# A change to a kernel

A Trainium2 kernel in raw Bass. Each change is traced through the code before it is run; then its result is given, and at the end why.

## The inputs

From the reference program:

~~~python
kernel_name = 'mk_gnn_resnorm_d4_gnn_r8_49c298'
~~~

The reference program's inputs, by name, type and shape:

~~~text
x: float32 [12500, 32]
src: int32 [412500]
dst: int32 [412500]
edge_attr_32: float32 [412500, 32]
edge_weight: float32 [412500]
L1_gnn_eps: float32 [5]
L1_gnn_W1: float32 [5, 32, 32]
L1_gnn_b1: float32 [5, 32]
L1_gnn_W2: float32 [5, 32, 32]
L1_gnn_b2: float32 [5, 32]
L2_gnn_weight: float32 [32, 32]
L3_gnn_w_src: float32 [32]
L3_gnn_w_tgt: float32 [32]
L3_gnn_gate_bias: float32 [1]
~~~

## The kernel

This version passes the check below. Parts that the changes do not touch are left out, as marked.

~~~python
from contextlib import ExitStack
import concourse.bass as bass
from concourse import mybir
F32 = mybir.dt.float32
BF16 = mybir.dt.bfloat16
F8 = mybir.dt.float8e4
I32 = mybir.dt.int32
ALU = mybir.AluOpType
ACT = mybir.ActivationFunctionType
X = mybir.AxisListType.X
P = 128
D = 32
G = 62
EC = P * G
HB = 98
NP = HB * P
BG = 14
# ... lines 18 to 21 left out
REC = D + 1
WIN = 256
YA = D + 1
# ... lines 25 to 32 left out
WHOLE = (P - 1) // 16 * 16
# ... lines 34 to 36 left out
        self.turn, self.slot = turn, slot
# ... lines 38 to 41 left out
        self.turn, self.place = turn, place
# ... lines 43 to 52 left out
        self.hs = slice(self.h0, self.h0 + self.n)
        self.across = slice(self.h0 * P, (self.h0 + self.n) * P)
    def ahead(self, k):
        past, place = divmod(self.place + k, self.per_turn)
# ... lines 57 to 64 left out
def build_program(nc, x, src, dst, edge_attr, edge_weight, eps, w1, b1, w2, b2, w_lin, w_src, w_tgt,
                  gate_bias, out):
    N = x.shape[0]
    E = src.shape[0]
    L = eps.shape[0]
    NCH = -(-E // EC)
# ... lines 71 to 76 left out
    NT = NP + 2 * P
    QUADS = E // (QUAD * TILE)
    TILES = QUAD * QUADS
    REST = N - (P - 1) * HB
# ... lines 81 to 86 left out
    w_dram = nc.dram_tensor("slot_weight", (NCH, P, HB), F32, kind="Internal").ap()
    x2p_dram = nc.dram_tensor("x2_parts", (NT, 3 * D), BF16, kind="Internal").ap()
# ... lines 89 to 92 left out
    with ExitStack() as ctx:
        def sb(name, shape, dt=F32, scope=ctx):
# ... lines 95 to 97 left out
        banks = ctx.enter_context(nc.psum_tensor("banks", [P, 8, BANK], F32))
        ident = sb("ident", [P, P])
        ident_bf = sb("ident_bf", [P, P], BF16)
        ones = sb("ones", [P, P])
        stack = sb("stack", [P, D])
# ... lines 103 to 106 left out
        eps_col = sb("eps_col", [P, 1])
# ... lines 108 to 110 left out
        xs = sb("xs", [P, HB, D])
        lodl = sb("lodl", [P, NCH, 2 * HB], BF16)
        stat = sb("stat", [P, HB])
# ... lines 114 to 126 left out
        earlier = sb("earlier", [P, G, P], BF16, sort)
# ... lines 128 to 151 left out
        before = sb("before", [P, 2, 31, HB, 2], BF16, sort)
# ... lines 153 to 156 left out
        parts = sb("parts", [P, HB, 3, D], BF16, mid)
        agg = sb("agg", [P, NT], F32, mid)
# ... lines 159 to 170 left out
        agg3 = sb("agg3", [P, NT], F32, late)
        w_all = sb("w_all", [P, NCH, HB], F32, late)
        parts3 = sb("parts3", [P, HB, 3, YA], BF16, late)
# ... lines 174 to 187 left out
        dis = sb("dis", [P, HB], F32, late)
# ... lines 189 to 232 left out
        rooms = (room01, room01, room23, room23)
        grid = banks[:, :, :].rearrange("p c n -> p (c n)")[:, 0:HB * D].rearrange("p (b f) -> p b f", f=D)
# ... lines 235 to 238 left out
        far_p = far(5, WIN, 1)
# ... lines 240 to 245 stand in the diff
            sem("lows_made"), sem("lows_turned"), sem("base_made"), sem("base_spread"))
# ... lines 247 to 265 left out
        added = {q: sem(f"added{q}") for q in (0, 1, 3)}
# ... lines 267 to 276 left out
        weights_in, pass_kept = sem("weights_in"), hot_t_made[3]
        turned = {q: sem(f"turned{q}") for q in (0, 1, 3)}
        params_cleared = {q: sem(f"params_cleared{q}") for q in (1, 2)}
        params_in = {q: sem(f"params_in{q}") for q in (1, 2)}
        tabled = sem("tabled")
        inner_made = {q: sem(f"inner_made{q}") for q in (1, 2)}
        inner_turned = {q: sem(f"inner_turned{q}") for q in (1, 2)}
        inner_copied = {q: sem(f"inner_copied{q}") for q in (1, 2)}
        hidden, rectified = sem("hidden"), sem("rectified")
        projected = {q: sem(f"projected{q}") for q in (1, 2)}
        evacuated = {q: sem(f"evacuated{q}") for q in (1, 2)}
        centred = [sem(f"centred{q}") for q in range(4)]
        rooted = [sem(f"rooted{q}") for q in range(4)]
        ready = [sem(f"ready{q}") for q in range(4)]
        stored = [sem(f"stored{q}") for q in range(4)]
# ... lines 292 to 313 left out
        def chunks(eng, first=0):
# ... lines 315 to 350 left out
        def node_view(table, cols):
            return table[0:NP, cols].rearrange("(l h) f -> l h f", h=HB)
# ... lines 353 to 357 left out
        def _(sp):
# ... lines 359 to 424 left out
            def load_params(layer):
                room = rooms[layer]
                if layer == 1:
                    sp.wait_ge(params_cleared[1], 2)
                    for q in range(4):
                        d = slice(q * D, (q + 1) * D)
                        sp.dma_start(room.w1_row[d, d], w1[last_layer, :, :]).then_inc(params_in[1], 16)
                        sp.dma_start(room.w2_row[d, d], w2[last_layer, :, :]).then_inc(params_in[1], 16)
                        sp.dma_start(room.b1_col[d, :], b1[last_layer, :].rearrange("(n a) -> n a", a=1)
                                     ).then_inc(params_in[1], 16)
                    sp.dma_start(room.b2_all, b2[last_layer:last_layer + 1, :].to_broadcast([P, D])
                                 ).then_inc(params_in[1], 16)
                    sp.dma_start(room.scale, row(eps)[:, last_layer:last_layer + 1].to_broadcast([P, 1])
                                 ).then_inc(params_in[1], 16)
                if layer == 2:
                    sp.wait_ge(params_cleared[2], 1)
                    for q in range(4):
                        d = slice(q * D, (q + 1) * D)
                        sp.dma_start(room.wt[d, 0, d], w_lin).then_inc(params_in[2], 16)
                    sp.dma_start(room.vec_src, row(w_src).to_broadcast([P, D])).then_inc(params_in[2], 16)
# ... lines 445 to 457 stand in the diff
                             .rearrange("c h r -> c (h r)").to_broadcast([P, BG * P])
# ... lines 459 to 462 left out
            def load_far(blk):
                sp.dma_start(dl_bc[:, blk.across],
# ... lines 465 to 476 left out
            def load_chunk(chunk, par):
                base = window_base(sp, chunk + 1)
                with nc.allow_non_contiguous_dma(reason="rows of four"):
                    sp.dma_start(b_win[:, par, :, :], bp_dram[bass.ds(base, WIN), :].rearrange(
                        "(a p) f -> p a f", p=P)).then_inc(chunk_in[1][par], 16)
            def fast():
# ... lines 483 to 491 stand in the diff
                first = Block(0, 0)
                for k in range(RING):
                    load_window(nth(k))
                for k in range(BPC):
                    load_dl(nth(k))
                for blk, more in by_pass():
# ... lines 498 to 500 left out
                    if more >= RING:
# ... lines 502 to 508 stand in the diff
                sp.wait_ge(near_out, 16 * BLOCKS)
# ... lines 510 to 537 left out
            def general():
                for layer in range(4):
                    sp.dma_start(z_dram.rearrange("(p a) q -> p a q", p=P),
                                 zeros[:, 0:REC].unsqueeze(1).to_broadcast([P, NT // P, REC])).then_inc(z_zeroed, 16)
                    load_tiles(layer)
                    sp.wait_ge(tiles_done, layer + 1)
                    sp.dma_start(rooms[layer].hs, node_view(z_dram, slice(0, D))).then_inc(z_back, 16)
                    if layer == 2:
                        with nc.allow_non_contiguous_dma(reason="one word per node"):
                            sp.dma_start(deg[:, :].unsqueeze(2), node_view(z_dram, slice(D, D + 1))
# ... lines 548 to 554 stand in the diff
                    if layer == 2:
                        sp.dma_start(node_view(y_dram, slice(0, D)), room23.hs).then_inc(stored[2], 16)
                        with nc.allow_non_contiguous_dma(reason="one word per node"):
                            sp.dma_start(node_view(y_dram, slice(D, D + 1)), room23.a.unsqueeze(2)
                                         ).then_inc(stored[2], 16)
                            sp.dma_start(node_view(y_dram, slice(D + 1, D + 2)), room23.b.unsqueeze(2)
                                         ).then_inc(stored[2], 16)
                        sp.wait_ge(stored[2], 48)
# ... lines 563 to 565 left out
        def _(pool):
            pool.memset(ident[:, :], 0.0).then_inc(made, 1)
# ... lines 568 to 611 left out
            def fast():
# ... lines 613 to 618 left out
            def general():
# ... lines 620 to 623 left out
                for layer in range(4):
                    table = general_tables[layer]
                    cols = table.shape[1]
                    half, past = layer // 2, 16 * QUADS * (layer % 2)
                    if layer:
                        pool.wait_ge(stored[layer - 1], 48 if layer == 3 else 16)
                    pool.wait_ge(z_zeroed, 16 * (layer + 1))
                    with pool.Fori(0, QUADS) as t:
                        wait_alone(pool, ends_in[layer], 32 * t + 32)
                        for j in range(QUAD):
# ... lines 634 to 644 left out
                            pool.indirect_dma_start(
                                out=z_dram, out_offset=bass.IndirectOffsetOnAxis(ap=gen.target, axis=0),
                                in_=gen.totals, in_offset=None, compute_op=ALU.add).then_inc(tile_out[half][j], 16)
                            wait_alone(pool, tile_out[half][j], 16 * t + (past + 16))
# ... lines 649 to 656 stand in the diff
            v.memset(src_n[96:P, NCH - 1, :], 1 << 21)
            dve.drain().then_inc(cleared, 1)
            v.memset(zeros[:, :], 0.0)
            v.memset(xs[:, :, :], 0.0)
            dve.drain().then_inc(cleared, 1)
            v.memset(eps_col[:, :], EPS)
            v.memset(windows[:, :], NP)
# ... lines 664 to 759 left out
            def split(parts_of, rest):
                for q in range(3):
                    v.tensor_copy(parts_of(q), rest)
                    dve.drain()
# ... lines 764 to 793 stand in the diff
                    v.tensor_scalar(dis[:, :], deg[:, :], 1.0, None, ALU.max)
                    dve.drain().then_inc(deg_made, 1)
                    dve.sem_inc(inner_made[2], 1)
                    dve.wait_ge(deg_rooted, 1)
# ... lines 798 to 860 stand in the diff
                ids = lodl[:, bass.ds(blk.chunk, 1), HB + blk.h0:HB + blk.h0 + blk.n].rearrange(
                    "p c (a t) -> p (c a) t", t=2)
                steps = iota_d[:, :, :] if q == 3 else far_d
                v.tensor_tensor(hot[:, blk.slot, 0:half], ids.unsqueeze(2).to_broadcast([P, half, WIN, 2]),
                                steps.unsqueeze(1).to_broadcast([P, half, WIN, 2]), ALU.is_equal
                                ).then_inc(hot_d_made[q], 1)
            def make_hot_t(q, blk):
# ... lines 868 to 872 left out
                v.tensor_tensor(by_two(hot_t[:, blk.slot, 0:blk.n * P]), by_two(lo_bc[:, blk.across]),
                                far_p.to_broadcast([P, blk.n * P // 2, 2]), ALU.is_equal).then_inc(hot_t_made[q], 1)
# ... lines 875 to 987 left out
            def sum_gated():
# ... lines 989 to 1023 left out
                dve.drain().then_inc(added[3], 1)
            def fast():
# ... lines 1026 to 1029 left out
                v.tensor_copy(room01.hs, xs[:, :, :])
                v.memset(agg[:, :], 0.0)
                dve.drain()
# ... lines 1033 to 1045 stand in the diff
                    dve.wait_ge(rows_out[slot], 16 * (TURNS + 1))
# ... lines 1047 to 1050 left out
                for layer in range(4):
                    half, past = layer // 2, 16 * QUADS * (layer % 2)
                    key = 0 if layer == 2 else 1
                    with dve.Fori(0, QUADS) as t:
                        for j in range(QUAD):
# ... lines 1056 to 1085 left out
                            if layer == 3:
                                dve.wait_ge(ends_got[j], 16 * t + 16)
                                v.tensor_tensor(gen.logit, gen.got[:, D:D + 1], gen.got2[:, D + 1:D + 2], ALU.add)
                                dve.drain().then_inc(gate_in, 1)
                                dve.wait_ge(gate_out, QUAD * t + (j + 1))
                                v.tensor_scalar(gen.msg[:, 0:D], gen.got[:, 0:D], gen.logit, None, ALU.mult)
                            dve.drain().then_inc(same_made, 1)
                            dve.wait_ge(tile_sum, number + 1)
                            v.tensor_copy(gen.totals, banks[0:TILE, 1, 0:REC])
# ... lines 1095 to 1101 stand in the diff
            s = nc.scalar
# ... lines 1103 to 1129 left out
            def copy_moved(c):
# ... lines 1131 to 1134 left out
                act.wait_ge(rows_out[c.slot], 16 * c.turn + 16)
                s.copy(rows_now[:, c.slot, :], banks[0:HB, 6, 0:2 * P]).then_inc(rows_copied, 1)
# ... lines 1137 to 1141 left out
            for c, last in chunks(act):
                if not last:
                    copy_prefixes(Chunk(c.turn + c.slot, 1 - c.slot))
# ... lines 1145 to 1153 stand in the diff
                def copy_rows(g):
                    act.wait_ge(inner_turned[layer], g + 1)
# ... lines 1156 to 1179 stand in the diff
                              .rearrange("c h r -> c (h r)").to_broadcast([P, blk.n * P])
# ... lines 1181 to 1259 left out
                    make_gate(blk)
# ... lines 1261 to 1276 stand in the diff
                        with act.Fori(0, TILES) as t:
                            act.wait_ge(gate_in, t + 1)
                            s.activation(gen.logit, gen.logit, ACT.Sigmoid).then_inc(gate_out, 1)
                    nodes(layer)
            fast_or_general(act, fast, general)
        @block.tensor
        def _(pe):
# ... lines 1284 to 1290 left out
            t.transpose(banks[0:NCH, 6, P:2 * P], high[:, :], ident[:, :]).then_inc(lows_turned, 1)
# ... lines 1292 to 1297 left out
            def count_before(c):
                pe.wait_ge(hot_h_made, c.number + 1)
                for g in range(G):
                    mm = t.matmul(banks[:, 0, 0:HB], band[:, P - 1 - g:2 * P - 1 - g], group_of(hot_h[:, c.slot], g),
                                  start=(g == 0), stop=(g == G - 1))
                mm.then_inc(grouped, 1)
                for k in range(FILLS):
# ... lines 1305 to 1307 left out
                    for j in range(4 if k < FILLS - 1 else 2):
                        g = 4 * k + j
                        sums = banks[:, 1 + k % 4, j * HB:(j + 1) * HB]
                        t.matmul(sums, below[:, :], group_of(hot_h[:, c.slot], g), start=True, stop=False)
                        mm = t.matmul(sums, earlier[:, g, :], in_group[:, :], start=False, stop=True)
                    mm.then_inc(prefixed, 1)
            def move(c):
                pe.wait_ge(moved_made, c.number + 1)
                for g in range(G):
                    mm = t.matmul(banks[:, 5, 0:2 * HB].rearrange("p (q h) -> p q h", q=2), group_of(hot_r, g),
                                  moved[:, :, g // 2, :, g % 2], start=(g == 0), stop=(g == G - 1))
                mm.then_inc(moved_done, 1)
                pe.wait_ge(lodl_made, c.number + 1)
                pe.wait_ge(rows_copied, c.number + 1)
                for q in (0, 1):
                    mm = t.matmul(banks[0:HB, 6, q * P:(q + 1) * P],
                                  lodl[:, bass.ds(c.number, 1), q * HB:(q + 1) * HB].rearrange("p c h -> p (c h)"),
                                  ident_bf[:, :], start=True, stop=True)
                mm.then_inc(rows_turned, 1)
            count_before(Chunk(0, 0))
            for c, last in chunks(pe):
                if not last:
                    count_before(Chunk(c.turn + c.slot, 1 - c.slot))
                move(c)
            pe.wait_ge(worst_made, 1)
# ... lines 1333 to 1357 stand in the diff
                    if layer == 1:
                        pe.wait_ge(rectified, g + 1)
                    if g >= 4:
# ... lines 1361 to 1384 stand in the diff
                         ).then_inc(summed[q], 2)
            def slots_of(blk, g):
                return slice(g * P, (g + 1) * P)
            def kept_of(blk, g):
                return slice((blk.h0 + g) * P, (blk.h0 + g + 1) * P)
            def sum_block(q, blk, rows, hot):
                pe.wait_ge(hot_d_made[q], blk.number + 1)
                if blk.b == 0:
                    pe.wait_ge(added[q], blk.chunk + 1)
                for g in range(blk.n):
                    mm = t.matmul(banks[0:3 * D, 6 + blk.par, 0:WIN], rows[:, g, :],
                                  hot[:, blk.slot, g // 2, :, g % 2], start=(blk.b == 0 and g == 0),
                                  stop=(blk.b == blk.per_chunk - 1 and g == blk.n - 1))
                mm.then_inc(summed[q], 1)
            def sum_sources():
                def gather(blk):
                    pe.wait_ge(hot_t_made[0], blk.number + 1)
                    for g in range(blk.n):
                        mm = t.matmul(banks[:, 2 * blk.slot + g // 5, 3 * D * (g % 5):3 * D * (g % 5 + 1)],
# ... lines 1404 to 1414 left out
            def sum_edges():
                def gather(blk):
                    pe.wait_ge(hot_t_made[1], blk.number + 1)
                    for g in range(BG):
                        for q in range(3):
                            mm = t.matmul(banks[:, blk.slot, D * g:D * g + D], hot_t[:, blk.slot, slots_of(blk, g)],
# ... lines 1421 to 1474 left out
            def sum_gated():
                def gather(blk):
# ... lines 1477 to 1479 left out
                    for g in range(BG):
# ... lines 1481 to 1484 left out
                        for k in (0, 1):
                            mm = t.matmul(banks[:, blk.third, at + YA:at + 36], hot_far[:, blk.b, k, slots_of(blk, g)],
                                          b_win[:, blk.par, k, 0:3], start=(k == 0), stop=(k == 1))
                    mm.then_inc(gathered[3], 1)
# ... lines 1489 to 1497 left out
            def fast():
# ... lines 1499 to 1517 stand in the diff
                        number = i + TILES * layer
                        pe.wait_ge(keys_made, number + 1)
                        t.matmul(banks[0:TILE, 0, 0:TILE], gen.wide, ident[0:TILE, 0:TILE], start=True, stop=True
                                 ).then_inc(keys_turned, 1)
                        pe.wait_ge(same_made, number + 1)
# ... lines 1523 to 1529 stand in the diff
def kernel(**inputs):
# ... lines 1531 to 1538 left out
        args.append(nc.dram_tensor(name, a.shape, mybir.dt.from_np(a.dtype), kind="ExternalInput").ap())
# ... lines 1540 to 1544 left out
~~~

## The check

Each version is built for the chip and then run in the instruction-level simulator with its race detector on. The run must end, and the outputs must be finite and agree with the reference within bounds. A version can fail by a data race, a semaphore race, a deadlock, NaN or inf, wrong values, a read of memory that it has not written, or a refusal by the build. The simulator fills memory that was never written with NaN and refuses most reads of bytes that still belong to an earlier tile. The race detector takes semaphore waits and drains, with what follows from them, as order. Queue order serves between TensorE's matmuls and transposes, except in the row-tile case below; on another engine it does not order a compute instruction's write after an earlier compute instruction's read, whatever the distance. It also counts as data races, when nothing orders them, two engines on one PSUM bank and 32-partition quadrant, reads included; two matmuls from different row tiles of one tiling mode into one bank and quadrant; and two Pool instructions in which different Q7 cores both read or both write the same 16 partitions, the cores being counted from each operand's start partition. A wait on an engine's compute instruction covers its earlier compute instructions. Most reads of SBUF or PSUM bytes last written under another tensor's name are refused, padding included.

## Change 1, to the kernel above

~~~diff
--- before.py
+++ after.py
@@ -240,6 +240,27 @@
         far_h, far_r = far(7, 0, HB), far(7, HB, P)
         far_lo, far_dl = far(7, HB + P, G // 2), far(7, HB + P + G // 2, G // 2)
         groups = [range(h, min(h + 4, HB)) for h in range(0, HB, 4)]
+        thirds, quarters = ((0, 32), (32, 64), (64, HB)), ((0, 24), (24, 48), (48, 72), (72, HB))
+        pieces = (thirds, quarters, thirds, thirds)
+        def groups_of(layer, k):
+            first, end = pieces[layer][k]
+            return range(first // 4, (end + 3) // 4)
+        def sums_at(layer, k):
+            first, end = pieces[layer][k]
+            if layer != 1:
+                return grid[:, first:end, :]
+            return banks[:, 2 * (k % 2):2 * (k % 2) + 2, :].rearrange("p c n -> p (c n)")[
+                :, 0:(end - first) * D].rearrange("p (b f) -> p b f", f=D)
+        def inner_at(layer, g):
+            if layer == 1:
+                return banks[:, 4, g % 2 * P:g % 2 * P + P]
+            return banks[:, g % 2, 0:P]
+        def hidden_at(g):
+            return banks[:, 5, g % 2 * P:g % 2 * P + P]
+        def projected_at(layer, g):
+            if layer == 1:
+                return banks[:, 6 + g % 2, g % 4 // 2 * P:g % 4 // 2 * P + P]
+            return banks[:, 4 + g % 4, 0:P]
         made, numbered, src_in, dst_in, x_in, cleared = (sem("made"), sem("numbered"), sem("src_in"), sem("dst_in"),
                                                          sem("x_in"), sem("cleared"))
         lows_made, lows_turned, base_made, base_spread = (
@@ -445,13 +466,19 @@
                     sp.dma_start(room.vec_tgt, row(w_tgt).to_broadcast([P, D])).then_inc(params_in[2], 16)
                     sp.dma_start(room.bias, row(gate_bias).to_broadcast([P, 1])).then_inc(params_in[2], 16)
             def store_out():
-                sp.wait_ge(ready[3], 1)
-                for first, end in ((0, WHOLE), (WHOLE, P - 1)):
-                    sp.dma_start(out[first * HB:end * HB, :].rearrange("(l h) f -> l h f", h=HB), xs[first:end, :, :]
-                                 ).then_inc(stored[3], 16)
-                sp.dma_start(out[(P - 1) * HB:N, :].rearrange("(l h) f -> l h f", h=REST), xs[P - 1:P, 0:REST, :]
-                             ).then_inc(stored[3], 16)
-                sp.wait_ge(stored[3], 48)
+                stores = 0
+                for k, (a, b) in enumerate(pieces[3]):
+                    sp.wait_ge(ready[3], k + 1)
+                    for first, end in ((0, WHOLE), (WHOLE, P - 1)):
+                        sp.dma_start(out[first * HB:end * HB, :].rearrange("(l h) f -> l h f", h=HB)[:, a:b, :],
+                                     xs[first:end, a:b, :]).then_inc(stored[3], 16)
+                        stores += 16
+                    if a < REST:
+                        end = min(b, REST)
+                        sp.dma_start(out[(P - 1) * HB + a:(P - 1) * HB + end, :].rearrange("(l h) f -> l h f", h=end - a),
+                                     xs[P - 1:P, a:end, :]).then_inc(stored[3], 16)
+                        stores += 16
+                sp.wait_ge(stored[3], stores)
             def load_dl(blk):
                 sp.dma_start(dl_bc[:, room_of(blk)],
                              row_dram[blk.chunk:blk.chunk + 1, 1, blk.h0:blk.h0 + BG, :]
@@ -483,9 +510,9 @@
                 load_params(1)
                 for slot in (0, 1):
                     sp.wait_ge(w_out[slot], 16 * (TURNS + 1))
-                sp.wait_ge(turned[1], 1)
+                sp.wait_ge(turned[1], len(pieces[1]))
                 sp.dma_start(w_all[:, :, :], w_dram.rearrange("c p h -> p c h")).then_inc(weights_in, 16)
-                sp.wait_ge(ready[1], 1)
+                sp.wait_ge(ready[1], len(pieces[1]))
                 sp.dma_start(node_view(x2p_dram, slice(0, 3 * D)), parts[:, :, :, :].rearrange("p h q f -> p h (q f)")
                              ).then_inc(stored[1], 16)
                 sp.wait_ge(stored[1], 16)
@@ -502,7 +529,7 @@
                         load_window(nth(blk.number + RING))
                     store_far(blk)
                 load_params(2)
-                sp.wait_ge(ready[2], 1)
+                sp.wait_ge(ready[2], len(pieces[2]))
                 with nc.allow_non_contiguous_dma(reason="rows of four"):
                     sp.dma_start(node_view(bp_dram, slice(0, 4)), room23.b_parts).then_inc(stored[2], 16)
                 sp.wait_ge(stored[2], 16)
@@ -548,7 +575,7 @@
                                          ).then_inc(z_back, 16)
                     load_params(layer)
                     if layer < 3:
-                        sp.wait_ge(ready[layer], 1)
+                        sp.wait_ge(ready[layer], len(pieces[layer]))
                     if layer < 2:
                         sp.dma_start(node_view(t_dram, slice(0, D)), xs[:, :, :]).then_inc(stored[layer], 16)
                         sp.wait_ge(stored[layer], 16)
@@ -649,8 +676,8 @@
                         pool.sem_inc(quads_done, 1)
                     pool.sem_inc(tiles_done, 1)
             fast_or_general(pool, fast, general)
-        across = lambda v: v.unsqueeze(2).to_broadcast([P, HB, D])
-        along = lambda v: v.unsqueeze(1).to_broadcast([P, HB, D])
+        across = lambda v: v.unsqueeze(2).to_broadcast([P, v.shape[1], D])
+        along = lambda v, n: v.unsqueeze(1).to_broadcast([P, n, D])
         @block.vector
         def _(dve):
             v = nc.vector
@@ -764,30 +791,93 @@
                     if q < 2:
                         v.tensor_tensor(rest, rest, parts_of(q), ALU.subtract)
                         dve.drain()
-            def nodes(layer, sums, fast):
-                room = rooms[layer]
+            def nodes(layer, fast):
+                room, cuts = rooms[layer], pieces[layer]
+                def sums_of(k):
+                    if not fast:
+                        return room.hs[:, cuts[k][0]:cuts[k][1], :]
+                    dve.wait_ge(turned[layer], k + 1)
+                    return sums_at(layer, k)
+                def centre(k):
+                    a, b = cuts[k]
+                    rows, temp, means = xs[:, a:b, :], room.tmp[:, a:b, :], stat[:, a:b]
+                    dve.drain()
+                    v.tensor_reduce(means, rows, X, ALU.add)
+                    dve.drain()
+                    v.tensor_scalar(means, means, 1.0 / D, None, ALU.mult)
+                    dve.drain()
+                    v.tensor_tensor(rows, rows, across(means), ALU.subtract)
+                    dve.drain()
+                    v.tensor_tensor(temp, rows, rows, ALU.mult)
+                    dve.drain()
+                    v.tensor_reduce(means, temp, X, ALU.add).then_inc(centred[layer], 1)
+                def scale(k):
+                    a, b = cuts[k]
+                    rows, roots = xs[:, a:b, :], stat[:, a:b]
+                    dve.wait_ge(rooted[layer], k + 1)
+                    v.reciprocal(roots, roots)
+                    dve.drain()
+                    v.tensor_tensor(rows, rows, across(roots), ALU.mult)
+                    dve.drain()
+                    if layer < 2 and fast:
+                        v.tensor_copy(room.hs[:, a:b, :], rows)
+                        dve.drain()
+                        split(lambda q: parts[:, a:b, q, :], room.hs[:, a:b, :])
+                    if layer == 2:
+                        temp = room.tmp[:, a:b, :]
+                        if k == 0:
+                            dve.wait_ge(params_in[2], 16 * 7)
+                        v.tensor_tensor(temp, rows, along(room.vec_src, b - a), ALU.mult)
+                        dve.drain()
+                        v.tensor_reduce(room.a[:, a:b], temp, X, ALU.add)
+                        dve.drain()
+                        v.tensor_tensor(temp, rows, along(room.vec_tgt, b - a), ALU.mult)
+                        v.tensor_tensor(room.hs[:, a:b, :], rows, across(dis[:, a:b]), ALU.mult)
+                        dve.drain()
+                        v.tensor_reduce(room.b[:, a:b], temp, X, ALU.add)
+                        if fast:
+                            split(lambda q: parts3[:, a:b, q, 0:D], room.hs[:, a:b, :])
+                        if k == len(cuts) - 1:
+                            dve.drain()
+                            v.tensor_scalar(room.b, room.b, room.bias, None, ALU.add)
+                            dve.drain()
+                            if fast:
+                                v.tensor_copy(room.b_left, room.b)
+                                v.memset(room.b_parts, 0.0)
+                                dve.drain()
+                                split(lambda q: parts3[:, :, q, D], room.a)
+                                split(lambda q: room.b_parts[:, :, q], room.b_left)
+                    dve.drain().then_inc(ready[layer], 1)
+                def add_inner(k):
+                    a, b = cuts[k]
+                    v.scalar_tensor_tensor(out=room.hs[:, a:b, :], in0=xs[:, a:b, :], scalar=room.scale, in1=sums_of(k),
+                                           op0=ALU.mult, op1=ALU.add)
+                    dve.drain().then_inc(inner_made[1], 1)
                 if layer == 1:
                     v.memset(room.w1_row, 0.0).then_inc(params_cleared[1], 1)
                     v.memset(room.w2_row, 0.0).then_inc(params_cleared[1], 1)
                     dve.wait_ge(tabled, 1)
                     v.tensor_copy(room.wt.rearrange("f a g -> f (a g)"), banks[:, 7, 0:2 * P]).then_inc(tabled, 1)
                     v.tensor_scalar(room.scale, room.scale, 1.0, None, ALU.add)
-                    if fast:
-                        dve.wait_ge(turned[1], 1)
                     dve.drain()
-                    v.scalar_tensor_tensor(out=room.hs, in0=xs[:, :, :], scalar=room.scale, in1=sums,
-                                           op0=ALU.mult, op1=ALU.add)
-                    dve.drain().then_inc(inner_made[1], 1)
-                    for g, blocks in enumerate(groups):
-                        dve.wait_ge(projected[1], g + 1)
-                        n = len(blocks)
-                        v.tensor_tensor(room.hs[:, blocks[0]:blocks[0] + n, :],
-                                        room.b2_all.unsqueeze(1).to_broadcast([P, n, D]),
-                                        banks[:, 4 + g % 4, 0:n * D].rearrange("p (b f) -> p b f", f=D), ALU.add
-                                        ).then_inc(evacuated[1], 1)
-                    dve.drain()
-                    v.scalar_tensor_tensor(out=xs[:, :, :], in0=room.hs, scalar=0.0, in1=xs[:, :, :],
-                                           op0=ALU.max, op1=ALU.add)
+                    add_inner(0)
+                    add_inner(1)
+                    for k, (a, b) in enumerate(cuts):
+                        for g in groups_of(1, k):
+                            dve.wait_ge(projected[1], g + 1)
+                            blocks = groups[g]
+                            n = len(blocks)
+                            v.tensor_tensor(room.hs[:, blocks[0]:blocks[0] + n, :],
+                                            room.b2_all.unsqueeze(1).to_broadcast([P, n, D]),
+                                            projected_at(1, g)[:, 0:n * D].rearrange("p (b f) -> p b f", f=D), ALU.add
+                                            ).then_inc(evacuated[1], 1)
+                        dve.drain()
+                        v.scalar_tensor_tensor(out=xs[:, a:b, :], in0=room.hs[:, a:b, :], scalar=0.0,
+                                               in1=xs[:, a:b, :], op0=ALU.max, op1=ALU.add)
+                        centre(k)
+                        scale(k)
+                        if k + 2 < len(cuts):
+                            add_inner(k + 2)
                 if layer == 2:
                     v.memset(room.wt, 0.0).then_inc(params_cleared[2], 1)
                     v.tensor_scalar(stat[:, :], deg[:, :], 1.0, None, ALU.min)
@@ -798,63 +888,31 @@
                     v.reciprocal(dis[:, :], dis[:, :])
                     dve.drain()
                     v.tensor_tensor(dis[:, :], dis[:, :], stat[:, :], ALU.mult)
-                    for g, blocks in enumerate(groups):
-                        dve.wait_ge(projected[2], g + 1)
-                        rows = xs[:, blocks[0]:blocks[-1] + 1, :]
-                        v.tensor_tensor(rows, rows, banks[:, 4 + g % 4, 0:len(blocks) * D].rearrange(
-                            "p (b f) -> p b f", f=D), ALU.add).then_inc(evacuated[2], 1)
-                if layer == 3:
-                    if fast:
-                        dve.wait_ge(turned[3], 1)
-                    v.tensor_tensor(room.hs, across(dis[:, :]), sums, ALU.mult)
                     dve.drain()
-                    v.tensor_tensor(xs[:, :, :], xs[:, :, :], room.hs, ALU.add)
-                if layer == 0:
-                    if fast:
-                        dve.wait_ge(turned[0], 1)
-                    v.tensor_tensor(xs[:, :, :], xs[:, :, :], sums, ALU.add)
-                dve.drain()
-                v.tensor_reduce(stat[:, :], xs[:, :, :], X, ALU.add)
-                dve.drain()
-                v.tensor_scalar(stat[:, :], stat[:, :], 1.0 / D, None, ALU.mult)
-                dve.drain()
-                v.tensor_tensor(xs[:, :, :], xs[:, :, :], across(stat[:, :]), ALU.subtract)
-                dve.drain()
-                v.tensor_tensor(room.tmp, xs[:, :, :], xs[:, :, :], ALU.mult)
-                dve.drain()
-                v.tensor_reduce(stat[:, :], room.tmp, X, ALU.add).then_inc(centred[layer], 1)
-                dve.wait_ge(rooted[layer], 1)
-                v.reciprocal(stat[:, :], stat[:, :])
-                dve.drain()
-                v.tensor_tensor(xs[:, :, :], xs[:, :, :], across(stat[:, :]), ALU.mult)
-                dve.drain()
-                if layer < 2 and fast:
-                    v.tensor_copy(room.hs, xs[:, :, :])
-                    if layer == 0:
-                        v.memset(agg[:, :], 0.0)
-                    dve.drain()
-                    split(lambda q: parts[:, :, q, :], room.hs)
-                if layer == 2:
-                    dve.wait_ge(params_in[2], 16 * 7)
-                    v.tensor_tensor(room.tmp, xs[:, :, :], along(room.vec_src), ALU.mult)
-                    dve.drain()
-                    v.tensor_reduce(room.a, room.tmp, X, ALU.add)
-                    dve.drain()
-                    v.tensor_tensor(room.tmp, xs[:, :, :], along(room.vec_tgt), ALU.mult)
-                    v.tensor_tensor(room.hs, xs[:, :, :], across(dis[:, :]), ALU.mult)
-                    dve.drain()
-                    v.tensor_reduce(room.b, room.tmp, X, ALU.add)
-                    dve.drain()
-                    v.tensor_scalar(room.b, room.b, room.bias, None, ALU.add)
-                    dve.drain()
-                    if fast:
-                        v.tensor_copy(room.b_left, room.b)
-                        v.memset(room.b_parts, 0.0)
-                        dve.drain()
-                        split(lambda q: parts3[:, :, q, 0:D], room.hs)
-                        split(lambda q: parts3[:, :, q, D], room.a)
-                        split(lambda q: room.b_parts[:, :, q], room.b_left)
-                dve.drain().then_inc(ready[layer], 1)
+                    for k in range(len(cuts)):
+                        for g in groups_of(2, k):
+                            dve.wait_ge(projected[2], g + 1)
+                            rows = xs[:, groups[g][0]:groups[g][-1] + 1, :]
+                            v.tensor_tensor(rows, rows, projected_at(2, g)[:, 0:len(groups[g]) * D].rearrange(
+                                "p (b f) -> p b f", f=D), ALU.add).then_inc(evacuated[2], 1)
+                        centre(k)
+                        if k:
+                            scale(k - 1)
+                    scale(len(cuts) - 1)
+                if layer in (0, 3):
+                    for k, (a, b) in enumerate(cuts):
+                        sums = sums_of(k)
+                        if layer == 3:
+                            v.tensor_tensor(room.hs[:, a:b, :], across(dis[:, a:b]), sums, ALU.mult)
+                            dve.drain()
+                            sums = room.hs[:, a:b, :]
+                        v.tensor_tensor(xs[:, a:b, :], xs[:, a:b, :], sums, ALU.add)
+                        centre(k)
+                        if layer == 0 and fast and k == len(cuts) - 1:
+                            v.memset(agg[:, :], 0.0)
+                        if k:
+                            scale(k - 1)
+                    scale(len(cuts) - 1)
             def make_hot_d(q, blk, hot):
                 dve.wait_ge(summed[q], blk.number + 1)
                 half = blk.n // 2
@@ -1033,13 +1091,13 @@
                 split(lambda q: parts[:, :, q, :], room01.hs)
                 dve.drain().then_inc(parts_made, 1)
                 sum_sources()
-                nodes(0, grid, True)
+                nodes(0, True)
                 sum_edges()
-                nodes(1, grid, True)
+                nodes(1, True)
                 sum_targets()
-                nodes(2, rooms[2].hs, True)
+                nodes(2, True)
                 sum_gated()
-                nodes(3, grid, True)
+                nodes(3, True)
             def general():
                 dve.wait_ge(moved_done, NCH + 1)
                 for slot in (0, 1):
@@ -1095,7 +1153,7 @@
                             dve.drain().then_inc(totals_made, 1)
                     back += 32 if layer == 2 else 16
                     dve.wait_ge(z_back, back)
-                    nodes(layer, rooms[layer].hs, False)
+                    nodes(layer, False)
             fast_or_general(dve, fast, general)
         @block.scalar
         def _(act):
@@ -1145,9 +1203,10 @@
                 copy_moved(c)
             for slot in (0, 1):
                 act.wait_ge(rows_out[slot], 16 * (TURNS + 1))
-            def root(layer):
-                act.wait_ge(centred[layer], 1)
-                s.activation(stat[:, :], stat[:, :], ACT.Sqrt, bias=eps_col[:, :], scale=1.0 / D
+            def root(layer, k):
+                a, b = pieces[layer][k]
+                act.wait_ge(centred[layer], k + 1)
+                s.activation(stat[:, a:b], stat[:, a:b], ACT.Sqrt, bias=eps_col[:, :], scale=1.0 / D
                              ).then_inc(rooted[layer], 1)
             def nodes(layer):
                 room = rooms[layer]
@@ -1156,24 +1215,33 @@
                     if layer == 2 and g >= 2:
                         act.wait_ge(projected[2], g - 1)
                     m = len(groups[g]) * D
-                    s.copy(room.inner[0:m, g % 2, :], banks[0:m, g % 2, 0:P]).then_inc(inner_copied[layer], 1)
+                    s.copy(room.inner[0:m, g % 2, :], inner_at(layer, g)[0:m, :]).then_inc(inner_copied[layer], 1)
                 if layer == 2:
                     act.wait_ge(deg_made, 1)
                     s.activation(dis[:, :], dis[:, :], ACT.Sqrt).then_inc(deg_rooted, 1)
-                    for g in range(len(groups)):
-                        copy_rows(g)
+                    for k in range(len(pieces[2])):
+                        for g in groups_of(2, k):
+                            copy_rows(g)
+                        if k:
+                            root(2, k - 1)
+                    root(2, len(pieces[2]) - 1)
                 if layer == 1:
-                    copy_rows(0)
-                    for g in range(len(groups)):
-                        if g + 1 < len(groups):
-                            copy_rows(g + 1)
-                        act.wait_ge(hidden, g + 1)
-                        if g >= 2:
-                            act.wait_ge(projected[1], g - 1)
-                        m = len(groups[g]) * D
-                        s.activation(room.inner2[0:m, g % 2, :], banks[0:m, 2 + g % 2, 0:P], ACT.Relu,
-                                     bias=room.b1_col[0:m, :]).then_inc(rectified, 1)
-                root(layer)
+                    for k in range(len(pieces[1])):
+                        some = groups_of(1, k)
+                        copy_rows(some[0])
+                        for g in some:
+                            if g + 1 in some:
+                                copy_rows(g + 1)
+                            act.wait_ge(hidden, g + 1)
+                            if g >= 2:
+                                act.wait_ge(projected[1], g - 1)
+                            m = len(groups[g]) * D
+                            s.activation(room.inner2[0:m, g % 2, :], hidden_at(g)[0:m, :], ACT.Relu,
+                                         bias=room.b1_col[0:m, :]).then_inc(rectified, 1)
+                        root(1, k)
+                if layer in (0, 3):
+                    for k in range(len(pieces[layer])):
+                        root(layer, k)
             def load_lo(blk):
                 act.dma_start(lo_bc[:, blk.across],
                               row_dram[bass.ds(blk.chunk, 1), 0, blk.hs, :]
@@ -1261,16 +1329,16 @@
             def fast():
                 act.wait_ge(parts_made, 1)
                 sum_sources()
-                root(0)
-                act.wait_ge(ready[0], 1)
+                nodes(0)
+                act.wait_ge(ready[0], len(pieces[0]))
                 sum_edges()
                 nodes(1)
-                act.wait_ge(ready[1], 1)
+                act.wait_ge(ready[1], len(pieces[1]))
                 sum_targets()
                 nodes(2)
-                act.wait_ge(ready[2], 1)
+                act.wait_ge(ready[2], len(pieces[2]))
                 sum_gated()
-                root(3)
+                nodes(3)
             def general():
                 for layer in range(4):
                     if layer == 3:
@@ -1333,25 +1401,22 @@
             t.matmul(banks[0:1, 7, BANK - 1:BANK], worst[:, 0:1], ones[:, 0:1], start=True, stop=False)
             t.matmul(banks[0:1, 7, BANK - 1:BANK], spread[:, 0:1], ones[0:NCH, 0:1], start=False, stop=True
                      ).then_inc(worst_summed, 1)
-            def turn_sums(q, table):
+            def turn_sums(q, table, k):
+                first, end = pieces[q][k]
+                by_block = table[:, 0:NP].rearrange("k (l h) -> k h l", h=HB)
+                place = sums_at(q, k)
+                for h in range(first, end):
+                    mm = t.matmul(place[:, h - first, :], by_block[:, h, :], stack[:, :], start=True, stop=True)
+                mm.then_inc(turned[q], 1)
+            def turn_all(q, table):
                 pe.wait_ge(added[q], NCH + 3)
-                by_block = table[:, 0:NP].rearrange("k (l h) -> k h l", h=HB)
-                for h in range(HB):
-                    mm = t.matmul(grid[:, h, :], by_block[:, h, :], stack[:, :], start=True, stop=True)
-                mm.then_inc(turned[q], 1)
-            def nodes(layer):
+                for k in range(len(pieces[q])):
+                    turn_sums(q, table, k)
+            def nodes(layer, fast):
                 room = rooms[layer]
-                if layer == 1:
-                    pe.wait_ge(params_in[1], 16 * 14)
-                    t.transpose(banks[:, 7, 0:P], room.w1_row, ident[:, :])
-                    t.transpose(banks[:, 7, P:2 * P], room.w2_row, ident[:, :]).then_inc(tabled, 1)
-                    pe.wait_ge(tabled, 2)
-                else:
-                    pe.wait_ge(params_in[2], 16 * 7)
-                pe.wait_ge(inner_made[layer], 1)
                 def turn(g):
                     blocks = groups[g]
-                    t.transpose(banks[0:len(blocks) * D, g % 2, 0:P],
+                    t.transpose(inner_at(layer, g)[0:len(blocks) * D, :],
                                 room.hs[:, blocks[0]:blocks[-1] + 1, :].rearrange("p b f -> p (b f)"),
                                 ident[:, :]).then_inc(inner_turned[layer], 1)
                 def project(g):
@@ -1361,24 +1426,44 @@
                         pe.wait_ge(evacuated[layer], g - 3)
                     rows = room.inner2 if layer == 1 else room.inner
                     m = len(groups[g]) * D
-                    t.matmul(banks[:, 4 + g % 4, 0:m], rows[0:m, g % 2, :],
+                    t.matmul(projected_at(layer, g)[:, 0:m], rows[0:m, g % 2, :],
                              room.wt[0:m, 1 if layer == 1 else 0, 0:m], start=True, stop=True
                              ).then_inc(projected[layer], 1)
-                turn(0)
-                for g in range(len(groups)):
-                    if g + 1 < len(groups):
-                        turn(g + 1)
-                    pe.wait_ge(inner_copied[layer], g + 1)
-                    if layer == 1:
-                        m = len(groups[g]) * D
-                        t.matmul(banks[0:m, 2 + g % 2, 0:P], room.wt[0:m, 0, 0:m], room.inner[0:m, g % 2, :],
-                                 start=True, stop=True).then_inc(hidden, 1)
-                        if g >= 1:
-                            project(g - 1)
-                    else:
+                if layer == 1:
+                    if fast:
+                        pe.wait_ge(added[1], NCH + 3)
+                        turn_sums(1, agg, 0)
+                    pe.wait_ge(params_in[1], 16 * 14)
+                    t.transpose(banks[:, 7, 0:P], room.w1_row, ident[:, :])
+                    t.transpose(banks[:, 7, P:2 * P], room.w2_row, ident[:, :]).then_inc(tabled, 1)
+                    if fast:
+                        turn_sums(1, agg, 1)
+                    pe.wait_ge(tabled, 2)
+                    for k in range(len(pieces[1])):
+                        some = groups_of(1, k)
+                        pe.wait_ge(inner_made[1], k + 1)
+                        turn(some[0])
+                        for g in some:
+                            if g + 1 in some:
+                                turn(g + 1)
+                            pe.wait_ge(inner_copied[1], g + 1)
+                            m = len(groups[g]) * D
+                            t.matmul(hidden_at(g)[0:m, :], room.wt[0:m, 0, 0:m], room.inner[0:m, g % 2, :],
+                                     start=True, stop=True).then_inc(hidden, 1)
+                            if g > some[0]:
+                                project(g - 1)
+                        project(some[-1])
+                        if fast and k + 2 < len(pieces[1]):
+                            turn_sums(1, agg, k + 2)
+                else:
+                    pe.wait_ge(params_in[2], 16 * 7)
+                    pe.wait_ge(inner_made[2], 1)
+                    turn(0)
+                    for g in range(len(groups)):
+                        if g + 1 < len(groups):
+                            turn(g + 1)
+                        pe.wait_ge(inner_copied[2], g + 1)
                         project(g)
-                if layer == 1:
-                    project(len(groups) - 1)
             null = zeros[:, :].bitcast(BF16)
             def start_sums(q):
                 t.matmul(banks[0:3 * D, 7, 0:WIN], null[0:1, 0:3 * D], null[0:1, 0:WIN], start=True, stop=True
@@ -1499,19 +1584,18 @@
                 pe.wait_ge(parts_made, 1)
                 start_sums(0)
                 sum_sources()
-                turn_sums(0, agg)
-                pe.wait_ge(ready[0], 1)
+                turn_all(0, agg)
+                pe.wait_ge(ready[0], len(pieces[0]))
                 start_sums(1)
                 sum_edges()
-                turn_sums(1, agg)
-                nodes(1)
-                pe.wait_ge(ready[1], 1)
+                nodes(1, True)
+                pe.wait_ge(ready[1], len(pieces[1]))
                 sum_targets()
-                nodes(2)
-                pe.wait_ge(ready[2], 1)
+                nodes(2, True)
+                pe.wait_ge(ready[2], len(pieces[2]))
                 start_sums(3)
                 sum_gated()
-                turn_sums(3, agg3)
+                turn_all(3, agg3)
             def general():
                 for layer in range(4):
                     with pe.Fori(0, TILES) as i:
@@ -1523,7 +1607,7 @@
                         t.matmul(banks[0:TILE, 1, 0:REC], gen.same, gen.msg, start=True, stop=True
                                  ).then_inc(tile_sum, 1)
                     if layer in (1, 2):
-                        nodes(layer)
+                        nodes(layer, False)
             fast_or_general(pe, fast, general)
 _INS = ["x", "src", "dst", "edge_attr_32", "edge_weight", "L1_gnn_eps", "L1_gnn_W1", "L1_gnn_b1",
         "L1_gnn_W2", "L1_gnn_b2", "L2_gnn_weight", "L3_gnn_w_src", "L3_gnn_w_tgt", "L3_gnn_gate_bias"]
~~~

### Trace

1. The diff, hunk by hunk.
 - Hunk 1: adds `pieces`, `groups_of`, `sums_at` (layer 1: banks 0-1 or 2-3), `inner_at` (layer 1: bank 4, halves by `g % 2`), `hidden_at` (bank 5, halves), `projected_at` (layer 1: banks 6-7).
 - Hunk 2: `store_out` stores per piece; `ready[3]`, `stored[3]`.
 - Hunks 3-5: SP waits on `turned[1]` and `ready[...]` become `len(pieces[...])`.
 - Hunk 6: `across` and `along` take a piece width.
 - Hunks 7-8: VectorE `nodes` split into `centre`, `scale`, `add_inner`; slices of `xs`, `stat`, `room.hs`, `parts`, `parts3`; the `agg` memset moves.
 - Hunks 9-10: VectorE call sites.
 - Hunks 11-13: ScalarE `root(layer, k)`, `copy_rows` from `inner_at`, Relu from `hidden_at`, new `ready` counts.
 - Hunks 14-17: TensorE `turn_sums` per piece, `turn_all`, the reordered layer 1 loop, call sites.

2. Piece arithmetic. `groups` has 25 entries for `HB = 98`; the last holds blocks 96-97. Thirds give groups 0-7, 8-15, 16-24. Quarters give 0-5, 6-11, 12-17, 18-24. Every group is covered once. The definition of `BANK` is left out; the Trainium skill, "PSUM — Partial Sum Buffer", gives 512 fp32 per bank. In `grid`, thirds cover columns 0-1023 (banks 0-1), 1024-2047 (banks 2-3) and 2048-3135 (banks 4-6). Quarters need 768, 768, 768 and 832 columns of a 1024-column pair, which fits.

3. Layer 0. Can VectorE read a bank that `turn_all` still writes? `sums_of(k)` waits `turned[0] >= k + 1`, and by step 2 piece k and piece k+1 share no bank. ScalarE's `root(0, k)` waits `centred[0] >= k + 1` and of `stat` touches `stat[:, a:b]` only, while `centre(k + 1)` works on the next slice. `scale(k)` waits `rooted[0] >= k + 1`. The moved `v.memset(agg...)` runs at k = 2, after the wait `turned[0] >= 3`, which covers every matmul that reads `agg`. `ready[0]` reaches 3, and TensorE and ScalarE wait for 3. Layer 0 holds no conflict in the printed lines.

4. Start of layer 1. TensorE issues `turn_sums(1, agg, 0)` into banks 0-1, two transposes into bank 7 with `tabled` = 1, then `turn_sums(1, agg, 1)` into banks 2-3. VectorE reads bank 7 after `wait_ge(tabled, 1)` and raises `tabled` to 2. `add_inner(0)` reads banks 0-1 after `turned[1] >= 1`, and `add_inner(1)` reads banks 2-3 after `turned[1] >= 2`. The banks in use at one time are distinct. The later projections into bank 7 follow `pe.wait_ge(tabled, 2)`.

5. Bank 4 in layer 1. `inner_at(1, g)` is `banks[:, 4, g % 2 * P:g % 2 * P + P]`. Before the change, even and odd groups used banks 0 and 1. Now group 0 uses columns 0-127 of bank 4 and group 1 uses columns 128-255 of bank 4. Both have m = 128, so both span all four quadrants.
 TensorE, k = 0: `pe.wait_ge(inner_made[1], 1)`, `turn(0)` with `inner_turned[1]` = 1, then in trip g = 0 `turn(1)`, and only afterwards `pe.wait_ge(inner_copied[1], 1)`. The body of `turn` is printed whole and holds no wait.
 ScalarE, k = 0: `copy_rows(0)` does `act.wait_ge(inner_turned[layer], g + 1)`, which is a wait for 1, then `s.copy(room.inner[0:m, 0, :], inner_at(1, 0)[0:m, :])`. The only other wait in `copy_rows` is under `layer == 2`.
 Is the transpose `turn(1)` ordered against the copy of group 0? The copy waits for value 1, which `turn(0)` supplies, so it is not after `turn(1)`. The transpose is issued before the wait on `inner_copied[1]`, so it is not after the copy. The Trainium skill, "PSUM — Partial Sum Buffer", states that two engines on one bank and quadrant collide even on disjoint columns, and the check counts that as a data race. A TensorE write and a ScalarE read of bank 4 are therefore unordered at the first group of layer 1.

6. Does the conflict repeat, and on which path? At g = 3, `turn(4)` follows `inner_copied[1] >= 3` from trip 2, which covers copies 0-2. Copy 3 waits only for `inner_turned[1] >= 4`, supplied by `turn(3)`, so it can overlap `turn(4)`. In the last piece, `turn(24)` with m = 64 and copy 23 meet in quadrants 0-1. TensorE's `general` calls `nodes(layer, False)` and ScalarE's calls `nodes(layer)`, with the same `inner_at`. The lines that choose the path are left out, but both paths contain this loop.

7. Bank 5. `hidden_at(g)` puts both parities in bank 5, where banks 2 and 3 served before. The Relu of group 0 waits `hidden >= 1`. The hidden matmul of group 1 waits `inner_copied[1] >= 2`, and ScalarE issues `copy_rows(1)` before the Relu of group 0, so that wait does not cover it. `project(0)`, with its wait on `rectified`, comes after that matmul. This is a second conflict of the same kind, one trip later than step 5.

8. Banks 6-7. `projected_at(1, g)` gives bank 6 for g = 0 and g = 2, at columns 0 and 128. `project(2)` has no `evacuated` wait, since that wait begins at `g >= 4` with `g - 3`. VectorE's read of group 0 in bank 6 waits only `projected[1] >= 1`, so `project(2)` is not ordered against it: a third conflict. For layer 2, four separate banks 4-7 remain and `evacuated[2] >= g - 3` covers group g - 4 in the same bank.

9. Reuse of banks 0-3. `turn_sums(1, agg, 2)` writes banks 0-1 after `inner_made[1] >= 1`, which follows the drain behind `add_inner(0)`. `turn_sums(1, agg, 3)` follows `inner_made[1] >= 2`. Both rewrites are ordered by those waits.

10. Deadlock in layer 1? VectorE `scale(0)` needs `rooted[1] >= 1`; ScalarE `root(1, 0)` needs `centred[1] >= 1`, which VectorE raises just before, after `projected[1] >= 6`. TensorE reaches `project(5)` inside piece 0, needing `rectified >= 6`, which ScalarE gives ahead of `root`. `add_inner(2)` needs `turned[1] >= 3`, issued right after `project(5)`. Piece 2 on TensorE needs `inner_made[1] >= 3`, raised after `scale(0)`. The chain advances. In layer 2, `root(2, 0)` follows copies 0-15 and needs `centred[2] >= 1`, which depends on groups 0-7 only, so no cycle forms.

11. Counts and stores. `turned[1]` and `ready[1]` end at 4, `ready[2]` and `ready[3]` at 3, as the waits ask. `stores` adds 16 for each DMA issued. `REST` depends on N; the `a < REST` and `min(b, REST)` guards bound the last partition's slice. No SBUF tensor is added, all PSUM writes in the changed lines stay with TensorE, and each VectorE instruction takes at most one PSUM input.

12. Weighing. Layer 0 and the start of layer 1 are ordered by the waits of steps 3 and 4. The first fault met is step 5: `turn(1)` writes bank 4 while `copy_rows(0)` may read it, with no semaphore or drain between them in either direction. That gap lies in the code itself and exists on every schedule and on both paths. The conflicts in bank 5 and bank 6 come after it and are of the same class. The version is expected to fail with a data race, a PSUM bank conflict between TensorE and ScalarE in layer 1.

Verdict before the run: it fails with a data race (chance of passing: 3 in 100).

### Result

The version failed with a data race.

~~~text
PsumBankConflict: PSUM bank conflict (core 0): Activation READ(banks) and the earlier PE WRITE(banks) both use PSUM bank 4, partitions 0-31, and nothing orders them: the earlier instruction is PE instruction #43733 and engine Activation is only synchronized with PE instructions through #43732.
Prior Instruction I-64375 :  PE Matmult out=[dt.float32@banks_set+2176:[[4096, 128], [1, 128]]] in=[dt.float32@ident_set:[[128, 128], [1, 128]], dt.float32@lo_bc_set+128:[[6272, 128], [1, 128]]] start_tensor_calc=True stop_tensor_calc=True is_transpose=True tile_size=(128, 128) tile_position=(0, 0)  update:S[inner_turned1]++1
Current Instruction I-38409 : ACT TensorCopy wait:S[inner_turned1]>=1 out=[dt.float32@hot_d_set+512:[[3584, 128], [1, 128]]] in=[dt.float32@banks_set+2048:[[4096, 128], [1, 128]]]  update:S[inner_copied1]++1
~~~

## Trying a fix

Step 5 found this fault: PE #43733 is `turn(1)`, writing bank 4 at column 128 (`banks_set+2176`); the ScalarE copy reads column 0 (`+2048`) after `inner_turned1` >= 1, so it knows PE only through #43732, `turn(0)`. Steps 7 and 8 name the same slip in banks 5 and 6-7; all three need waits.

~~~diff
--- before.py
+++ after.py
@@ -1423,6 +1423,7 @@
                     if layer == 1:
                         pe.wait_ge(rectified, g + 1)
-                    if g >= 4:
-                        pe.wait_ge(evacuated[layer], g - 3)
+                    lead = 2 if layer == 1 else 4
+                    if g >= lead:
+                        pe.wait_ge(evacuated[layer], g - lead + 1)
                     rows = room.inner2 if layer == 1 else room.inner
                     m = len(groups[g]) * D
@@ -1445,12 +1446,12 @@
                         turn(some[0])
                         for g in some:
+                            pe.wait_ge(inner_copied[1], g + 1)
                             if g + 1 in some:
                                 turn(g + 1)
-                            pe.wait_ge(inner_copied[1], g + 1)
+                            if g > some[0]:
+                                project(g - 1)
                             m = len(groups[g]) * D
                             t.matmul(hidden_at(g)[0:m, :], room.wt[0:m, 0, 0:m], room.inner[0:m, g % 2, :],
                                      start=True, stop=True).then_inc(hidden, 1)
-                            if g > some[0]:
-                                project(g - 1)
                         project(some[-1])
                         if fast and k + 2 < len(pieces[1]):
~~~

Each `turn(g + 1)` now follows copy g, each hidden matmul follows the Relu before it through `project(g - 1)`, and each layer 1 projection follows the evacuation two groups back. The new waits need only earlier groups, so no cycle forms, also at piece boundaries. What remains is a fault hidden behind the first: `room.tmp` and `parts` are now written while TensorE still works, and the placement of `room.tmp` in the rooms is not printed. Passing is likelier than not. Chance of passing: 80 in 100.

The patched version passed the check.

The run confirms that the three waits together pass the check; neither hunk was run alone, and the patched version was not run on a chip. It cures the fault with the order that the shared banks need. It gives up overlap between turn and copy, between hidden matmul and Relu, and between a projection and the evacuation two groups back.

## Why change 1 failed

The rule comes from the Trainium skill, "PSUM — Partial Sum Buffer": two engines may not use one bank and quadrant unordered, even on disjoint columns. The kernel before the change also issued `turn(g + 1)` before it waited for the copy of group g; its `banks[..., g % 2, 0:P]` kept neighbouring groups in banks 0 and 1, so a transpose and the copy of the group before it never met in one bank.

On a chip an overlap raises `PSUM_COLLISION` and readers mostly get wrong data.

The trace in hindsight. Step 5 decided it and holds. Step 2 took `BANK` as 512 with its definition left out; the message's offsets for bank 4 and its row of 4096 confirm it. Step 6 left open which path is taken, because the choosing lines are left out. Steps 7 and 8 were not reached in the failing run; the patched version orders both places.

To carry over. When a change moves accesses from separate PSUM banks into one bank, check each pair of accesses by two engines that now share a bank and quadrant: a semaphore wait, or what follows from it, must order one after the other, in either direction. Disjoint columns in the same bank and quadrant do not separate them.
